# A change to a kernel

A Trainium2 kernel in raw Bass. Each change is traced through the code before it is run; then its result is given, and at the end why.

## The inputs

The reference program's inputs, by name, type and shape:

~~~text
L0_attn_x: float32 [4, 2048, 256]
L0_attn_weight_qkv: float32 [256, 768]
L0_attn_out_w: float32 [256, 256]
L0_attn_out_b: float32 [256]
L0_ffn_W_r: float32 [256, 256]
L0_ffn_W_k: float32 [256, 256]
L0_ffn_W_v: float32 [256, 256]
L0_ffn_mu_r: float32 [256]
L0_ffn_mu_k: float32 [256]
~~~

## The kernel

This version passes the check below. Parts that the changes do not touch are left out, as marked.

~~~python
from contextlib import ExitStack
import concourse.bass as bass
from concourse import mybir
F32 = mybir.dt.float32
F32R = mybir.dt.float32r
F16 = mybir.dt.float16
ALU = mybir.AluOpType
ACT = mybir.ActivationFunctionType
AX = mybir.AxisListType
P = 128
BLK = 512
EPS = 1e-5
LN2 = 0.6931471805599453
def sandwich(nc, x, w_qkv, out_w, out_b, w_r, w_k, w_v, mu_r, mu_k, out):
    NB, N, D = x.shape
    LOW = D // 4
    HALVES = D // P
    NJ = N // BLK
    NT = BLK // P
    NC = N // BLK
    NKT = N // P
    RT = 2
    ROWS = RT * P
# ... lines 24 to 27 left out
    RING = 3
    assert D == 2 * P and N % BLK == 0 and NJ == 4 and NT == 4 and UNITS == 8 and PER == 2 * NJ
    X_EXP = 11
# ... lines 31 to 39 left out
    LOWER = (11, 14)
    FIRST_EXP = (7, 8)
    FIRST_HIGH = (7, 9)
    FIRST_LOWER = (10, 13)
# ... lines 44 to 74 left out
    GATE_NORM = 62
    FINISH = 63
    STORE = 65
# ... lines 78 to 84 stand in the diff
    SLOTS = UNITS * H
    LEFT = H - 8
    TURN_LEFT = H - 5
    KEYS_LEFT = H - 6
    FEED_LEFT = H - 7
    xb = x.rearrange("b (j t p) d -> b j p t d", p=P, t=NT)
# ... lines 91 to 93 left out
    with ctx:
        def sb(name, shape, dt=F32):
            return ctx.enter_context(nc.sbuf_tensor(name, shape, dt))
        def sem(name):
            return ctx.enter_context(nc.semaphore(name))
        def bank(name):
            return ctx.enter_context(nc.psum_tensor(name, [P, BLK], F32))
        ident = sb("ident", [P, P])
        twos = sb("twos", [P, P])
        OUT, KEY, REC, VAL = range(4)
        wt_hi = sb("wt_hi", [P, 4, HALVES, D], F16)
        wt_lo = sb("wt_lo", [P, 4, HALVES, D], F16)
        qk_hi = sb("qk_hi", [P, HALVES, D], F16)
        qk_lo = sb("qk_lo", [P, HALVES, D], F16)
        bias_row = sb("bias_row", [P, D])
        mu = sb("mu", [P, 2, HALVES])
        minus_half = sb("minus_half", [P, NT])
# ... lines 111 to 138 left out
        planes = sb("planes", [P, 2, NKT, 3, P], F16)
        turned = sb("turned", [P, 2, NKT, 3, P], F16)
        pst = sb("pst", [P, 2, NT, 6])
        pmv = sb("pmv", [P, 2, NT, 2])
        pvar = sb("pvar", [P, 2, NT])
        prstd = sb("prstd", [P, 2, NT])
# ... lines 145 to 148 left out
        probs = sb("probs", [P, 2, RT, N])
        p_hi = sb("p_hi", [P, 2, N], F16)
        p_lo = sb("p_lo", [P, 2, N], F16)
# ... lines 152 to 156 left out
        exp_bias = sb("exp_bias", [P, 2])
# ... lines 158 to 195 left out
        S = [bank(f"S{i}") for i in range(RING)]
        Y = [bank(f"Y{i}") for i in range(2)]
        M = [bank(f"M{i}") for i in range(3)]
        QUERY_BANK = TURN_BANK = M[0]
# ... lines 200 to 204 left out
        def pair(ap):
            return ap.rearrange("p (t d) -> p t d", t=2)
# ... lines 207 to 215 left out
        def exp_at(k, first, later):
            for t in range(RT):
                h = at(k, first[t])
                if h == 0:
                    return h, t
                h = at(k, later[t])
                if h is not None and h > 0:
                    return h, t
            return None
        def prep(k, offset):
            for b in range(1, NB):
                for i in range(NJ):
                    if (b - 1) * PER * UNITS + PREP + PREP_EVERY * i + offset == k:
                        return b * NJ + i
            return None
        qk_in = sem("qk_in"); vo_in = sem("vo_in"); w_in = sem("w_in"); vec_in = sem("vec_in")
        ident_zero = sem("ident_zero"); ident_made = sem("ident_made"); consts_made = sem("consts_made")
        w_half_made = sem("w_half_made"); w_rounded = sem("w_rounded"); w_turned = sem("w_turned")
        w_copied = sem("w_copied"); qk_multiplied = sem("qk_multiplied"); out_multiplied = sem("out_multiplied")
# ... lines 235 to 243 left out
        scales_made = sem("scales_made"); feed_part_made = sem("feed_part_made")
        w_hi_made = sem("w_hi_made"); w_lo_made = sem("w_lo_made")
# ... lines 246 to 257 stand in the diff
        res_in = [sem(f"res_in{i}") for i in range(2)]
        stored = [sem(f"stored{i}") for i in range(2)]
# ... lines 260 to 275 left out
        waited = sem("waited")
        stage = f32(pt_hi[:, 1].rearrange("p k q -> p (k q)"))
        stage_qkv = [stage[:, 0:3 * D], stage[:, 3 * D:6 * D]]
        stage_w = f32(pt_lo[:, 1].rearrange("p k q -> p (k q)")).rearrange("p (w h c) -> p w h c", w=4, h=HALVES)
        w_half = rec.rearrange("p t d -> p (t d)").bitcast(F16)[:, 0:3 * D]
        turned_w = res.rearrange("p i t c -> p (i t c)").rearrange("p (w h c) -> p w h c", w=4, h=HALVES)
        QK_COLS, V_COLS = slice(0, 2 * D), slice(2 * D, 3 * D)
        STAGED = (out_w, w_k, w_r, w_v)
        QK_BANK, FOLD_BANK, PEAK_BANK, PEAKS_BANK = Y[1], M[2], M[0], Y[0]
        TURN_BANKS = [S[0], S[1], Y[0], M[1], M[1], Y[1], Y[0]]
        first = [xs[:, 0], xs[:, 1], gate.rearrange("p i t d -> p (i t) d"), att.rearrange("p i t d -> p (i t) d")]
        WEIGHTS = ((REC, TURN_BANKS[5]), (OUT, FOLD_BANK), (KEY, TURN_BANKS[4]), (VAL, relu))
        last_hi = planes[:, 0].rearrange("p k l d -> p (k l d)")[:, 0:NKT * ROWS].rearrange("p (k q) -> p k q", q=ROWS)
        last_lo = turned[:, 0].rearrange("p k l d -> p (k l d)")[:, 0:NKT * ROWS].rearrange("p (k q) -> p k q", q=ROWS)
# ... lines 290 to 292 left out
            return last_lo if h == H - 1 else pt_lo[:, h % 2]
        def keys_bank(h):
# ... lines 295 to 300 stand in the diff
        @block.sync
# ... lines 302 to 326 stand in the diff
                if h == H - 1 and t == 0:
                    sp.wait_ge(pv_done, (NB - 1) * PER)
                if 2 <= h < H - 1 and t == 0:
                    sp.wait_ge(pv_done, h - 1)
# ... lines 331 to 337 stand in the diff
                    sp.wait_ge(xt_made, h)
                sp.wait_ge(mix_hi_made, h + 1)
                sp.wait_ge(mix_lo_made, h + 1)
                sp.dma_start_transpose(mxt.rearrange("p l t e r -> p (l t e) r"),
                                       mx.rearrange("p l t e d -> p (l t e d)")).then_inc(mix_in, 16)
            def load_residual(h):
                if h >= 2:
                    sp.wait_ge(res_made, (h - 1) * RT)
                sp.dma_start(x_res[:, h % 2], xh[h]).then_inc(res_in[h % 2], 16)
            def store(h):
                sp.wait_ge(out_made, (h + 1) * RT)
                sp.dma_start(oh[h], gate[:, h % 2]).then_inc(stored[h % 2], 16)
# ... lines 350 to 370 stand in the diff
                for t in range(RT):
                    if (h := at(k, TURN_P[t])) is not None:
                        turn_high(h, t)
                        turn_low(h, t)
                if (n := prep(k, PREP_TURN)) is not None:
                    turn_planes(n)
# ... lines 377 to 399 left out
            for i in range(2):
                sp.wait_ge(stored[i], H // 2 * 16)
        @block.gpsimd
        def _(pool):
            pool.memset(ident[:, :], 0.0).then_inc(ident_zero, 1)
            pool.memset(minus_half[:, :], -0.5).then_inc(consts_made, 1)
            pool.memset(zeros[:, :], 0.0).then_inc(consts_made, 1)
            pool.wait_ge(ident_zero, 1)
            pool.affine_select(out=ident[:, :], in_=ident[:, :], compare_op=ALU.not_equal, fill=1.0, base=0,
                               pattern=[[-1, P]], channel_multiplier=1).then_inc(ident_made, 1)
# ... lines 410 to 415 stand in the diff
                if n >= NJ + 2:
                    pool.wait_ge(pre_normed, (n - 1) * NT)
                pool.tensor_scalar(pvar[:, i, :], pmv[:, i, :, 1], EPS, 2.0 ** (-2 * X_EXP), ALU.add,
# ... lines 419 to 429 stand in the diff
                pool.tensor_tensor(row_square[:, :], top[:, ROW_0:ROW_0 + 1], top[:, ROW_1:ROW_1 + 1],
                                   ALU.add).then_inc(row_square_made, 1)
                pool.wait_ge(row_square_made, 1)
                pool.tensor_tensor(inv_row[:, :], row_square[:, :], minus_half[:, 0:1], ALU.pow).then_inc(inv_row_made, 1)
                pool.wait_ge(inv_top_made, 1)
                pool.tensor_scalar(bias_row[:, :], bias_row[:, :], inv_top[:, OUT:OUT + 1], 0.0, ALU.mult,
                                   ALU.add).then_inc(bias_scaled, 1)
                pool.tensor_tensor(att_part[:, :], inv_top[:, OUT:OUT + 1], inv_top[:, OUT:OUT + 1],
                                   ALU.mult).then_inc(att_part_made, 1)
                pool.wait_ge(att_part_made, 1)
                for t in range(RT):
                    pool.tensor_scalar(att_eps[:, t:t + 1], att_part[:, :], EPS, 0.0, ALU.mult, ALU.add).then_inc(att_eps_made, 1)
                pool.tensor_scalar(mix_shrink[:, 0:1], top[:, MU:MU + 1], 2.0 ** -MIX_EXP, 0.0, ALU.mult,
                                   ALU.add).then_inc(mix_part_made, 1)
                pool.wait_ge(mix_part_made, 1)
                pool.tensor_tensor(mix_shrink[:, 1:2], mix_shrink[:, 0:1], mix_shrink[:, 0:1], ALU.mult).then_inc(scales_made, 1)
                pool.tensor_tensor(rec_part[:, :], top[:, REC:REC + 1], top[:, MU:MU + 1], ALU.mult).then_inc(parts_made, 1)
                pool.wait_ge(inv_row_made, 1)
                pool.tensor_tensor(key_part[:, :], top[:, KEY:KEY + 1], inv_row[:, :], ALU.mult).then_inc(parts_made, 1)
                pool.tensor_tensor(inv_row_mix[:, :], inv_row[:, :], inv_top[:, MU:MU + 1], ALU.mult).then_inc(parts_made, 1)
                pool.wait_ge(parts_made, 3)
                pool.tensor_scalar(rec_scale[:, :], rec_part[:, :], 2.0 ** (-1 - MIX_EXP - W_EXP), 0.0, ALU.mult,
                                   ALU.add).then_inc(scales_made, 1)
                pool.tensor_scalar(key_scale[:, :], key_part[:, :], 2.0 ** (3 - MIX_EXP - W_EXP), 0.0, ALU.mult,
                                   ALU.add).then_inc(scales_made, 1)
                pool.tensor_tensor(feed_scale[:, 0:1], inv_row_mix[:, :], inv_row_mix[:, :], ALU.mult).then_inc(feed_part_made, 1)
                pool.wait_ge(feed_part_made, 1)
                pool.tensor_tensor(feed_scale[:, 1:2], feed_scale[:, 0:1], inv_top[:, VAL:VAL + 1],
                                   ALU.mult).then_inc(feed_part_made, 1)
                pool.wait_ge(feed_part_made, 2)
                pool.tensor_tensor(feed_scale[:, 0:1], feed_scale[:, 1:2], feed_scale[:, 1:2], ALU.mult).then_inc(feed_part_made, 1)
# ... lines 461 to 519 left out
            def mix_low(h):
# ... lines 521 to 523 left out
                pool.tensor_tensor(mx[:, 1], att[:, h % 2].rearrange("p t (e d) -> p t e d", e=HALVES), mx[:, 0],
                                   ALU.subtract).then_inc(mix_lo_made, 1)
            def mix_in_sum(h):
# ... lines 527 to 531 left out
                pool.tensor_tensor(xt[:, h % 2, :, 1:ROWS + 1].rearrange("p e (t r) -> p t e r", t=RT), mxt[:, 0], mxt[:, 1],
                                   ALU.add).then_inc(xt_made, 1)
            def differences(h):
# ... lines 535 to 539 left out
                pool.tensor_tensor(diff[:, :, :], xt[:, h % 2, :, 1:ROWS + 1], xt[:, h % 2, :, 0:ROWS],
                                   ALU.subtract).then_inc(diff_made, 1)
            def split_low(h, i):
# ... lines 543 to 545 left out
                pool.tensor_tensor(xm_lo[:, i], mixed[:, i], xm_hi[:, i], ALU.subtract).then_inc(xm_lo_made[i], 1)
            def squares_low(h):
# ... lines 548 to 551 left out
                pool.tensor_tensor(sq_lo[:, :, :], square[:, :, :], sq_hi[:, :, :], ALU.subtract).then_inc(sq_lo_made, 1)
            def finish(h):
                if h >= LEFT:
                    pool.wait_ge(out_made, h * RT)
                for t in range(RT):
# ... lines 557 to 567 stand in the diff
            pre_rsqrt(3)
# ... lines 569 to 574 stand in the diff
                    squares_low(h)
                if (h := at(k, GATE_RSQRT)) is not None:
                    gate_rsqrt(h, h + 1)
# ... lines 578 to 591 left out
                if (n := prep(k, PREP_RSQRT)) is not None:
                    pre_rsqrt(n)
# ... lines 594 to 631 left out
        def _(act):
            def copy(out_, in_, scale=1.0):
                return act.activation(out_, in_, ACT.Copy, scale=scale)
            def round_weights(i, cols, loaded, loads):
                act.wait_ge(loaded, loads * 16)
                copy(w_half[:, cols], stage_qkv[0][:, cols]).then_inc(w_half_made, 1)
                act.wait_ge(w_half_made, i + 1)
                copy(stage_qkv[0][:, cols], w_half[:, cols]).then_inc(w_rounded, 1)
            def weight_turned(i, scale=1.0):
                act.wait_ge(w_turned, i + 1)
                copy(turned_w[:, i], pair(TURN_BANKS[i][:, :]), scale).then_inc(w_copied, 1)
# ... lines 643 to 647 left out
            def keep_val():
                act.wait_ge(w_turned, 7)
                copy(relu[:, :, :], pair(TURN_BANKS[6][:, :])).then_inc(val_kept, 1)
# ... lines 651 to 655 left out
            def qk_high():
                act.wait_ge(w_scale_made, 1)
                act.activation(qk_hi[:, :, :], pair(QK_BANK[:, :]), ACT.Identity, scale=w_scale[:, 0:1]).then_inc(qk_hi_made, 1)
            def pre_norm(n):
                i = n % 2
                act.wait_ge(pre_shift_made, n - NJ + 1)
                for t in range(NT):
# ... lines 663 to 675 stand in the diff
                    act.wait_ge(s_done, (h - 1) * UNITS)
                copy(q_hi[:, h % 2], pair(QUERY_BANK[:, :]), 2.0 ** -Q_EXP).then_inc(q_hi_made, 1)
            def exponents(h, t):
# ... lines 679 to 681 left out
                act.activation(probs[:, h % 2, t, :], probs[:, h % 2, t, :], ACT.Exp, bias=exp_bias[:, t:t + 1],
                               scale=kappa[:, 0:1], accum_out=row_sum[:, h % 4, t:t + 1]).then_inc(exp_made, 1)
            def probs_high(h, t):
                act.wait_ge(exp_made, h * RT + t + 1)
                if h >= 1:
                    act.wait_ge(pt_in[t], 32 * h)
                copy(p_hi[:, t, :], probs[:, h % 2, t, :]).then_inc(p_hi_made, 1)
            def attended_high(h):
# ... lines 690 to 692 left out
                copy(y_hi[:, :, :], pair(Y[h % 2][:, :]), 2.0 ** -(P_EXP + X_EXP)).then_inc(y_hi_made, 1)
# ... lines 694 to 717 left out
            def carry(h):
# ... lines 719 to 722 left out
                if (h + 1) % PER == 0:
                    copy(xt[:, (h + 1) % 2, :, 0], zeros[:, :]).then_inc(carried, 1)
                else:
                    copy(xt[:, (h + 1) % 2, :, 0], xt[:, h % 2, :, ROWS]).then_inc(carried, 1)
            def split_high(h, i):
# ... lines 728 to 730 left out
                copy(xm_hi[:, i], mixed[:, i]).then_inc(xm_hi_made[i], 1)
            def receptance(h):
# ... lines 733 to 735 left out
                act.activation(rec[:, :, :], pair(REC_BANK[:, :]), ACT.Tanh,
                               scale=rec_scale[:, 0:1]).then_inc(rec_made, 1)
            def squares(h):
# ... lines 739 to 741 left out
                act.activation(relu[:, :, :], pair(keys_bank(h)[:, :]), ACT.Relu).then_inc(relu_made, 1)
# ... lines 743 to 747 left out
            def gate_norm(h, shifts):
# ... lines 749 to 751 left out
                for t in range(RT):
                    act.activation(gate[:, h % 2, t, :], gate[:, h % 2, t, :], ACT.Identity, bias=gshift[:, t:t + 1],
# ... lines 754 to 768 stand in the diff
                    attended_high(h)
                if (ht := exp_at(k, FIRST_EXP, EXP)) is not None:
                    exponents(*ht)
                if (ht := exp_at(k, FIRST_HIGH, HIGH)) is not None:
                    probs_high(*ht)
# ... lines 774 to 788 left out
                if (h := at(k, Q_HIGH)) is not None and h >= 1:
                    query_high(h)
                if (h := at(k, GATE_NORM)) is not None:
                    gate_norm(h, h + 1)
                if (n := prep(k, PREP_NORM)) is not None:
                    pre_norm(n)
                if (n := prep(k, PREP_HIGH)) is not None:
                    planes_high(n)
# ... lines 797 to 849 left out
            squares(H - 1)
            gate_norm(H - 2, H - 2)
# ... lines 852 to 881 stand in the diff
            def weight_factors():
                dve.wait_ge(peak_summed, 1)
# ... lines 884 to 886 left out
                dve.tensor_scalar(kappa[:, :], w_sum[:, :], SCALE * 2.0 ** -22, None, ALU.mult).then_inc(kappa_made, 1)
                dve.tensor_scalar(minus_kappa[:, :], w_sum[:, :], -SCALE * 2.0 ** -22, None, ALU.mult).then_inc(kappa_made, 1)
                dve.wait_ge(w_inv_made, 1)
                dve.tensor_scalar(w_scale[:, :], w_inv[:, :], 2.0 ** A_EXP, None, ALU.mult).then_inc(w_scale_made, 1)
            def qk_low():
                dve.wait_ge(qk_hi_made, 1)
                dve.scalar_tensor_tensor(out=qk_lo[:, :, :], in0=pair(QK_BANK[:, :]), scalar=w_scale[:, 0:1],
                                         in1=qk_hi[:, :, :], op0=ALU.mult, op1=ALU.subtract).then_inc(qk_lo_made, 1)
            def weight_low(i):
                w, from_ = WEIGHTS[i]
# ... lines 897 to 907 stand in the diff
                dve.tensor_reduce(peaks[:, OUT:OUT + 1], FOLD_BANK[:, :], AX.X, ALU.max,
                                  apply_absolute_value=True).then_inc(peaks_made, 1)
            def diagonal_of_peaks():
# ... lines 911 to 913 left out
                dve.tensor_scalar(peak_diag[:, :], ident[0:PEAKS, 0:PEAKS], peak_of[:, 0:1], None, ALU.mult).then_inc(diag_made, 1)
            def tops():
# ... lines 916 to 918 left out
                dve.tensor_scalar(top[:, MU:MU + 1], top[:, MU:MU + 1], 1.0, None, ALU.add).then_inc(top_made, 1)
# ... lines 920 to 922 left out
                dve.tensor_scalar(weight_scale_of[:, :], inv_top[:, OUT:VAL + 1], 2.0 ** W_EXP, None,
                                  ALU.mult).then_inc(weight_scale_made, 1)
            def query_low(h):
                dve.wait_ge(q_hi_made, h + 1)
                dve.scalar_tensor_tensor(out=q_lo[:, h % 2], in0=pair(QUERY_BANK[:, :]), scalar=2.0 ** -Q_EXP,
                                         in1=q_hi[:, h % 2], op0=ALU.mult, op1=ALU.subtract).then_inc(q_lo_made, 1)
            def score_out(k):
                h, u = divmod(k, UNITS)
# ... lines 931 to 937 stand in the diff
                    row_bias(h, t, k)
            def row_bias(h, t, k):
                n = h * RT + t + 1
                dve.wait_ge(s_copied, k + 1)
                dve.tensor_scalar(max_copy[:, t, :], chunk_max[:, t, :], 1.0, None, ALU.mult, ALU.max,
                                  accum_out=row_max[:, t:t + 1]).then_inc(max_made, 1)
                dve.wait_ge(max_made, n)
                dve.tensor_scalar(exp_bias[:, t:t + 1], row_max[:, t:t + 1], minus_kappa[:, 0:1], P_EXP * LN2,
                                  ALU.mult, ALU.add).then_inc(bias_made, 1)
            def probs_low(h, t):
                dve.wait_ge(p_hi_made, h * RT + t + 1)
                dve.tensor_tensor(p_lo[:, t, :], probs[:, h % 2, t, :], p_hi[:, t, :], ALU.subtract).then_inc(p_lo_made, 1)
            def attended_low(h):
                dve.wait_ge(y_hi_made, h + 1)
                dve.scalar_tensor_tensor(out=y_lo[:, :, :], in0=pair(Y[h % 2][:, :]), scalar=2.0 ** -(P_EXP + X_EXP),
                                         in1=y_hi[:, :, :], op0=ALU.mult, op1=ALU.subtract).then_inc(y_lo_made, 1)
            def inverse_sums(h):
                dve.wait_ge(exp_made, (h + 1) * RT)
                dve.reciprocal(inv_sum[:, h % 4, :], row_sum[:, h % 4, :]).then_inc(inv_made, 1)
            def attention(h):
# ... lines 958 to 963 left out
                for t in range(RT):
                    dve.scalar_tensor_tensor(out=att[:, h % 2, t, :], in0=OUT_BANK[:, t * D:(t + 1) * D],
                                             scalar=inv_sum[:, h % 4, t:t + 1], in1=bias_row[:, :],
                                             op0=ALU.mult, op1=ALU.add).then_inc(att_made, 1)
            def attention_stats(h):
                for t in range(RT):
                    dve.wait_ge(att_made, h * RT + t + 1)
                    dve.bn_stats(ast[:, t, :], att[:, h % 2, t, :]).then_inc(a_stats, 1)
# ... lines 972 to 974 left out
                dve.sem_inc(waited, 1)
# ... lines 976 to 1027 left out
            def differences(h):
# ... lines 1029 to 1032 left out
                dve.tensor_tensor(diff[:, :, :], xt[:, h % 2, :, 1:ROWS + 1], xt[:, h % 2, :, 0:ROWS],
                                   ALU.subtract).then_inc(diff_made, 1)
            def split_low(h, i):
# ... lines 1036 to 1038 left out
                dve.tensor_tensor(xm_lo[:, i], mixed[:, i], xm_hi[:, i], ALU.subtract).then_inc(xm_lo_made[i], 1)
            def squares_low(h):
# ... lines 1041 to 1044 left out
                dve.tensor_tensor(sq_lo[:, :, :], square[:, :, :], sq_hi[:, :, :], ALU.subtract).then_inc(sq_lo_made, 1)
            def finish(h):
                if h >= LEFT:
                    dve.wait_ge(out_made, h * RT)
                for t in range(RT):
                    dve.wait_ge(g_normed, h * RT + t + 1)
                    dve.tensor_tensor(gate[:, h % 2, t, :], gate[:, h % 2, t, :], res[:, h % 4, t, :],
                                       ALU.add).then_inc(out_made, 1)
            def attention_norm(h):
                dve.wait_ge(a_rstd_made, h + 1)
                dve.wait_ge(att_normed, h * RT)
                for t in range(RT):
                    o = att[:, h % 2, t, :]
                    dve.tensor_scalar(o, o, amv[:, t, 0:1], arstd[:, t:t + 1], ALU.subtract, ALU.mult).then_inc(att_normed, 1)
            def gate_norm(h):
                dve.wait_ge(g_rstd_made, h + 1)
                dve.wait_ge(g_normed, h * RT)
# ... lines 1062 to 1092 stand in the diff
                    attention_stats(h)
                if (h := at(k, GATE_STATS)) is not None:
                    gated_stats(h)
# ... lines 1096 to 1100 left out
                if (h := at(k, Q_LOW)) is not None and h >= 1:
                    query_low(h)
                if (h := at(k, INVERT)) is not None:
                    inverse_sums(h)
                if (n := prep(k, PREP_STATS)) is not None:
                    pre_stats_of(n)
# ... lines 1107 to 1112 stand in the diff
                    diagonal_of_peaks()
                if k == TOPS_AT:
                    tops()
# ... lines 1116 to 1122 left out
            probs_low(H - 1, 0)
# ... lines 1124 to 1126 left out
            probs_low(H - 1, 1)
# ... lines 1128 to 1187 left out
        def _(pe):
            def three(out_, a_hi, a_lo, b_hi, b_lo, start, stop):
                pe.matmul(out_, a_hi, b_hi, start=start, stop=False)
                pe.matmul(out_, a_hi, b_lo, start=False, stop=False)
# ... lines 1192 to 1198 stand in the diff
                    cols = slice(m * P, (m + 1) * P)
                    to = pair(QUERY_BANK[:, :])[:, m, :]
                    pe.matmul(to, qk_hi[:, 0, cols], low, start=True, stop=False)
                    pe.matmul(to, qk_lo[:, 0, cols], low, start=False, stop=False)
                    pe.matmul(to, qk_hi[:, 1, cols], high, start=False, stop=False)
                    pe.matmul(to, qk_hi[:, 1, cols], rest, start=False, stop=False)
                    mm = pe.matmul(to, qk_lo[:, 1, cols], high, start=False, stop=True)
                mm.then_inc(q_done, 1)
            def scores(k):
                h, u = divmod(k, UNITS)
# ... lines 1209 to 1212 left out
                if h % PER == 0 and t == 0:
                    pe.wait_ge(xt_in[c], 16 * (b + 1))
                if k >= RING:
                    pe.wait_ge(s_copied, k - RING + 1)
                rows, kts = slice(t * P, (t + 1) * P), slice(c * NT, (c + 1) * NT)
                low, high, rest = (turned[:, b % 2, kts, l, :] for l in range(3))
                to = S[k % RING][:, :]
                pe.matmul(to, q_hi[:, h % 2, 0, rows], low, start=True, stop=False)
                pe.matmul(to, q_lo[:, h % 2, 0, rows], low, start=False, stop=False)
                pe.matmul(to, q_hi[:, h % 2, 1, rows], high, start=False, stop=False)
                pe.matmul(to, q_hi[:, h % 2, 1, rows], rest, start=False, stop=False)
                pe.matmul(to, q_lo[:, h % 2, 1, rows], high, start=False, stop=True).then_inc(s_done, 1)
            def attend(h, kt):
# ... lines 1226 to 1235 left out
                to = pair(Y[h % 2][:, :])
# ... lines 1237 to 1243 left out
                mm = pe.matmul(to[:, 1, :], rest, p_h, start=False, stop=final, skip_group_check=True)
# ... lines 1245 to 1249 left out
            def by_rows(to, a_hi, a_lo, w, done):
                for t in range(RT):
                    rows = slice(t * P, (t + 1) * P)
                    for e in range(HALVES):
                        mm = three(to[:, t * D:(t + 1) * D], a_hi[:, e, rows], a_lo[:, e, rows],
# ... lines 1255 to 1265 left out
            def turn_mix_in(h):
# ... lines 1267 to 1269 left out
                for e in range(HALVES):
                    for t in range(RT):
                        mm = pe.transpose(TURN_BANK[:, e * ROWS + t * P:e * ROWS + (t + 1) * P],
                                          att[:, h % 2, t, e * P:(e + 1) * P], ident[:, :])
                mm.then_inc(mix_in_turned, 1)
# ... lines 1275 to 1281 left out
            def mix_keys(h, projects_begun):
# ... lines 1283 to 1288 left out
                for m in range(HALVES):
                    cols = slice(m * P, (m + 1) * P)
                    for e in range(HALVES):
                        mm = three(pair(keys_bank(h)[:, :])[:, m, :], wt_hi[:, KEY, e, cols], wt_lo[:, KEY, e, cols],
                                   xm_hi[:, 1, e, :], xm_lo[:, 1, e, :], e == 0, e == HALVES - 1)
                mm.then_inc(key_done, 1)
            def feed(h):
# ... lines 1296 to 1299 left out
                else:
                    pe.wait_ge(rec_made, h + 1)
# ... lines 1302 to 1313 stand in the diff
                    for h in range(HALVES):
                        mm = pe.matmul(to[:, e * D:(e + 1) * D], turned_w[:, a, h, e * P:(e + 1) * P],
# ... lines 1316 to 1330 stand in the diff
                scores(k)
                for v in range(UNITS):
                    if (h := at(k, VALUES + v)) is not None:
# ... lines 1334 to 1340 left out
                if (h := at(k, FEED)) is not None:
                    feed(h)
# ... lines 1343 to 1348 stand in the diff
                    pe.wait_ge(w_in, (len(STAGED) - 1) * 16)
                    for i in range(4, 7):
                        turn_weight(i)
                if k == PEAKS_TURN_AT:
# ... lines 1353 to 1355 left out
                    pe.transpose(PEAKS_BANK[0:PEAKS, 0:P], peaks[:, :], ident[:, :]).then_inc(peaks_turned, 1)
# ... lines 1357 to 1414 left out
~~~

## The check

Each version is built for the chip and then run in the instruction-level simulator with its race detector on. The run must end, and the outputs must be finite and agree with the reference within bounds. A version can fail by a data race, a semaphore race, a deadlock, NaN or inf, wrong values, a read of memory that it has not written, or a refusal by the build. The simulator fills memory that was never written with NaN and refuses most reads of bytes that still belong to an earlier tile. The race detector takes semaphore waits and drains, with what follows from them, as order. Queue order serves between TensorE's matmuls and transposes, except in the row-tile case below; on another engine it does not order a compute instruction's write after an earlier compute instruction's read, whatever the distance. It also counts as data races, when nothing orders them, two engines on one PSUM bank and 32-partition quadrant, reads included; two matmuls from different row tiles of one tiling mode into one bank and quadrant; and two Pool instructions in which different Q7 cores both read or both write the same 16 partitions, the cores being counted from each operand's start partition. A wait on an engine's compute instruction covers its earlier compute instructions. Most reads of SBUF or PSUM bytes last written under another tensor's name are refused, padding included.

## Change 1, to the kernel above

~~~diff
--- before.py
+++ after.py
@@ -78,7 +78,11 @@
     QUERY = -6
     Q_HIGH = -5
     Q_LOW = -3
-    PREP, PREP_EVERY = 20, 12
+    NORMS_AT = (0, 1)
+    V_AT = 1
+    WEIGHT_PEAKS_AT = 4
+    FIRST_LOW = 2
+    PREP, PREP_EVERY = 23, 11
     PREP_LOAD, PREP_STATS, PREP_RSQRT, PREP_NORM, PREP_HIGH, PREP_LOWER, PREP_TURN = -8, 0, 1, 2, 4, 5, 6
     FOLD_AT, WEIGHTS_AT, VAL_AT, PEAKS_AT, PEAKS_TURN_AT, DIAGONAL_AT, SPREAD_AT, TOPS_AT = 3, 5, 6, 8, 11, 12, 15, 16
     W_HIGH_AT, W_LOW_AT = (17, 19), (18, 20)
@@ -246,12 +250,14 @@
         x_in = [sem(f"x_in{i}") for i in range(NJ)]
         pre_stats = sem("pre_stats"); pre_moments = sem("pre_moments"); pre_eps = sem("pre_eps")
         pre_rstd = sem("pre_rstd"); pre_normed = sem("pre_normed")
+        half_in = sem("half_in"); half_eps = sem("half_eps"); half_rstd = sem("half_rstd"); half_hi_made = sem("half_hi_made")
+        half_lo_made = sem("half_lo_made"); half_turned_in = sem("half_turned_in")
         pre_turned = sem("pre_turned"); pre_shift_made = sem("pre_shift_made")
         plane_hi_made = sem("plane_hi_made"); plane_lo_made = sem("plane_lo_made")
         xt_in = [sem(f"xt_in{i}") for i in range(NC)]
         q_done = sem("q_done"); q_hi_made = sem("q_hi_made"); q_lo_made = sem("q_lo_made")
         s_done = sem("s_done"); s_copied = sem("s_copied"); max_made = sem("max_made"); bias_made = sem("bias_made")
-        exp_made = sem("exp_made"); p_hi_made = sem("p_hi_made"); p_lo_made = sem("p_lo_made")
+        exp_made = sem("exp_made"); p_hi_made = sem("p_hi_made"); p_lo_made = sem("p_lo_made"); p_lo_first = sem("p_lo_first")
         pt_in = [sem(f"pt_in{i}") for i in range(RT)]
         pv_done = sem("pv_done"); y_hi_made = sem("y_hi_made"); y_lo_made = sem("y_lo_made")
         inv_made = sem("inv_made"); o_done = sem("o_done"); att_made = sem("att_made")
@@ -295,6 +301,10 @@
             return KEYS_LEFT_BANK if h >= KEYS_LEFT else KEY_BANK
         def feed_bank(h):
             return FEED_LEFT_BANK if h >= FEED_LEFT else FEED_BANK
+        def low_made(h, t):
+            if h < FIRST_LOW and t == 0:
+                return p_lo_first, h + 1
+            return p_lo_made, h * RT + t + 1 - min(h + 1 if t == 1 else h, FIRST_LOW)
         def rows_of(n):
             return first[n] if n < NJ else xs[:, n % 2]
         block = ctx.enter_context(nc.Block())
@@ -302,25 +312,31 @@
         def _(sp):
             def load_x(n):
                 b, i = divmod(n, NJ)
-                to, done = rows_of(n), x_in[n % NJ]
-                sp.dma_start(to[:, :, 0:LOW], xb[b, i, :, :, D - LOW:D]).then_inc(done, 16)
-                sp.dma_start(to[:, :, LOW:2 * LOW], xb[b, i, :, :, 0:LOW]).then_inc(done, 16)
-                sp.dma_start(to[:, :, 2 * LOW:D], xb[b, i, :, :, LOW:D - LOW]).then_inc(done, 16)
+                sp.dma_start(rows_of(n)[:, :, :], xb[b, i]).then_inc(x_in[i], 16)
+            def load_half(a, done):
+                sp.dma_start(rows_of(0)[:, a * RT:(a + 1) * RT, :], xb[0, 0, :, a * RT:(a + 1) * RT, :]).then_inc(done, 16)
             def reload_x(n):
-                sp.wait_ge(plane_lo_made, NJ if n < NJ + 2 else n - 1)
+                sp.wait_ge(plane_lo_made, NJ - 1 if n < NJ + 2 else n - 2)
                 load_x(n)
             def load_qkv(cols, done):
-                sp.dma_start(stage_qkv[0][0:LOW, cols], w_qkv[D - LOW:D, cols]).then_inc(done, 16)
-                sp.dma_start(stage_qkv[0][LOW:P, cols], w_qkv[0:LOW, cols]).then_inc(done, 16)
+                sp.dma_start(stage_qkv[0][0:LOW, cols], w_qkv[0:LOW, cols]).then_inc(done, 16)
+                sp.dma_start(stage_qkv[0][LOW:P, cols], w_qkv[D - LOW:D, cols]).then_inc(done, 16)
                 sp.dma_start(stage_qkv[1][:, cols], w_qkv[LOW:D - LOW, cols]).then_inc(done, 16)
             def turn_planes(n):
                 b, i = divmod(n, NJ)
                 kts = slice(i * NT, (i + 1) * NT)
                 if b >= 2 and i == 0:
                     sp.wait_ge(s_done, (b - 1) * PER * UNITS)
-                sp.wait_ge(plane_lo_made, n + 1)
+                sp.wait_ge(plane_lo_made, n)
+                sp.wait_ge(plane_hi_made, 2 * n)
                 sp.dma_start_transpose(turned[:, b % 2, kts].rearrange("p k l t -> p (k l) t"),
                                        planes[:, b % 2, kts].rearrange("p k l d -> p (k l d)")).then_inc(xt_in[i], 16)
+            def turn_half(a, done):
+                kts = slice(a * RT, (a + 1) * RT)
+                sp.wait_ge(half_lo_made, a + 1)
+                sp.wait_ge(half_hi_made, 2 * (a + 1))
+                sp.dma_start_transpose(turned[:, 0, kts].rearrange("p k l t -> p (k l) t"),
+                                       planes[:, 0, kts].rearrange("p k l d -> p (k l d)")).then_inc(done, 16)
             def turn_high(h, t):
                 if h == 1 and t == 0:
                     sp.wait_ge(w_turned, 7)
@@ -331,7 +347,7 @@
                 sp.wait_ge(p_hi_made, h * RT + t + 1)
                 sp.dma_start_transpose(turned_high(h)[:, :, t * P:(t + 1) * P], p_hi[:, t, :]).then_inc(pt_in[t], 16)
             def turn_low(h, t):
-                sp.wait_ge(p_lo_made, h * RT + t + 1)
+                sp.wait_ge(*low_made(h, t))
                 sp.dma_start_transpose(turned_low(h)[:, :, t * P:(t + 1) * P], p_lo[:, t, :]).then_inc(pt_in[t], 16)
             def turn_mix(h):
                 if h >= 1:
@@ -350,21 +366,25 @@
             def load_weight(i):
                 sp.dma_start(stage_w[:, i], STAGED[i].rearrange("(h p) c -> p h c", p=P)).then_inc(vo_in if i == 0 else w_in, 16)
             load_qkv(QK_COLS, qk_in)
-            for n in range(NJ):
-                load_x(n)
+            load_half(0, half_in)
+            load_half(1, x_in[0])
+            load_x(1)
+            load_x(2)
+            turn_half(0, half_turned_in)
+            load_x(3)
+            turn_half(1, xt_in[0])
             load_qkv(V_COLS, vo_in)
             load_weight(0)
-            turn_planes(0)
             load_weight(1)
-            turn_planes(1)
             load_weight(2)
             load_weight(3)
+            turn_planes(1)
+            for i, m in enumerate((mu_r, mu_k)):
+                for h in range(HALVES):
+                    sp.dma_start(mu[:, i, h:h + 1], m[h * P:(h + 1) * P].rearrange("(p a) -> p a", a=1)).then_inc(vec_in, 16)
             turn_planes(2)
             turn_planes(3)
             sp.dma_start(bias_row[:, :], out_b.rearrange("(a n) -> a n", a=1).broadcast_to([P, D])).then_inc(vec_in, 16)
-            for i, m in enumerate((mu_r, mu_k)):
-                for h in range(HALVES):
-                    sp.dma_start(mu[:, i, h:h + 1], m[h * P:(h + 1) * P].rearrange("(p a) -> p a", a=1)).then_inc(vec_in, 16)
             for k in range(SLOTS):
                 if (h := at(k, TURN_MIX)) is not None:
                     turn_mix(h)
@@ -410,6 +430,13 @@
             pool.memset(twos[:, :], 2.0).then_inc(ident_made, 1)
             pool.memset(xt[:, 0, :, 0:1], 0.0).then_inc(carried, 1)
             pool.wait_ge(consts_made, 2)
+            def half_rsqrt(a):
+                tiles = slice(a * RT, (a + 1) * RT)
+                pool.wait_ge(pre_moments, (a + 1) * RT)
+                pool.tensor_scalar(pvar[:, 0, tiles], pmv[:, 0, tiles, 1], EPS, 2.0 ** (-2 * X_EXP), ALU.add,
+                                   ALU.mult).then_inc(half_eps, 1)
+                pool.wait_ge(half_eps, a + 1)
+                pool.tensor_tensor(prstd[:, 0, tiles], pvar[:, 0, tiles], minus_half[:, 0:RT], ALU.pow).then_inc(half_rstd, 1)
             def pre_rsqrt(n):
                 i = n % 2
                 pool.wait_ge(pre_moments, (n + 1) * NT)
@@ -419,11 +446,11 @@
                                    ALU.mult).then_inc(pre_eps, 1)
                 if n >= NJ:
                     pool.tensor_scalar(pminus[:, i, :], pmv[:, i, :, 0], -1.0, 0.0, ALU.mult, ALU.add).then_inc(pre_turned, 1)
-                pool.wait_ge(pre_eps, n + 1)
+                pool.wait_ge(pre_eps, n)
                 pool.tensor_tensor(prstd[:, i, :], pvar[:, i, :], minus_half[:, :], ALU.pow).then_inc(pre_rstd, 1)
                 if n >= NJ:
                     pool.wait_ge(pre_turned, n - NJ + 1)
-                    pool.wait_ge(pre_rstd, n + 1)
+                    pool.wait_ge(pre_rstd, n)
                     pool.tensor_tensor(pshift[:, i, :], pminus[:, i, :], prstd[:, i, :], ALU.mult).then_inc(pre_shift_made, 1)
             def scales():
                 pool.wait_ge(top_made, 1)
@@ -557,11 +584,15 @@
                     pool.wait_ge(g_normed, h * RT + t + 1)
                     pool.tensor_tensor(gate[:, h % 2, t, :], gate[:, h % 2, t, :], res[:, h % 4, t, :],
                                        ALU.add).then_inc(out_made, 1)
+            def probs_low(h, t):
+                pool.wait_ge(p_hi_made, h * RT + t + 1)
+                pool.tensor_tensor(p_lo[:, t, :], probs[:, h % 2, t, :], p_hi[:, t, :], ALU.subtract).then_inc(p_lo_first, 1)
             def planes_low(n):
-                pool.wait_ge(plane_hi_made, n + 1)
-                pool.tensor_tensor(planes[:, 0, n * NT:(n + 1) * NT, 2, :], rows_of(n)[:, :, P:D],
+                pool.wait_ge(plane_hi_made, 2 * n)
+                pool.tensor_tensor(planes[:, 0, n * NT:(n + 1) * NT, 2, :], rows_of(n)[:, :, LOW:D - LOW],
                                    planes[:, 0, n * NT:(n + 1) * NT, 1, :], ALU.subtract).then_inc(plane_lo_made, 1)
-            pre_rsqrt(0)
+            half_rsqrt(0)
+            half_rsqrt(1)
             pre_rsqrt(1)
             pre_rsqrt(2)
             planes_low(1)
@@ -569,6 +600,8 @@
             planes_low(2)
             planes_low(3)
             for k in range(SLOTS):
+                if (ht := exp_at(k, FIRST_LOWER, LOWER)) is not None and ht[1] == 0 and ht[0] < FIRST_LOW:
+                    probs_low(*ht)
                 if k == TOPS_AT + 1:
                     scales()
                 if (h := at(k, SQUARE_LOW)) is not None:
@@ -663,13 +696,21 @@
                     o = rows_of(n)[:, t, :]
                     act.activation(o, o, ACT.Identity, bias=pshift[:, i, t:t + 1],
                                    scale=prstd[:, i, t:t + 1]).then_inc(pre_normed, 1)
+            def copy_high(n, tiles, done):
+                b, i = divmod(n, NJ)
+                to, rows = planes[:, b % 2, i * NT + tiles.start:i * NT + tiles.stop], rows_of(n)[:, tiles]
+                copy(to[:, :, 0].rearrange("p t (s c) -> p t s c", s=2),
+                     rows.rearrange("p t (s c) -> p t s c", c=LOW)[:, :, 0:4:3]).then_inc(done, 1)
+                copy(to[:, :, 1], rows[:, :, LOW:D - LOW]).then_inc(done, 1)
+            def half_high(a):
+                act.wait_ge(pre_normed, (a + 1) * RT)
+                copy_high(0, slice(a * RT, (a + 1) * RT), half_hi_made)
             def planes_high(n):
                 b, i = divmod(n, NJ)
                 if b >= 2 and i == 0:
                     act.wait_ge(pv_done, (b - 1) * PER)
                 act.wait_ge(pre_normed, (n + 1) * NT)
-                copy(planes[:, b % 2, i * NT:(i + 1) * NT, 0:2, :],
-                     rows_of(n).rearrange("p t (l d) -> p t l d", l=2)).then_inc(plane_hi_made, 1)
+                copy_high(n, slice(0, NT), plane_hi_made)
             def query_high(h):
                 act.wait_ge(q_done, h + 1)
                 if h >= 2:
@@ -754,15 +795,15 @@
                                    scale=grstd[:, t:t + 1]).then_inc(g_normed, 1)
             round_weights(0, QK_COLS, qk_in, 3)
             weight_turned(0)
-            weight_turned(1)
-            planes_high(0)
+            half_high(0)
+            half_high(1)
             qk_high()
+            query_high(0)
+            planes_high(1)
             round_weights(1, V_COLS, vo_in, 4)
-            planes_high(1)
+            planes_high(2)
             weight_turned(2)
-            query_high(0)
             weight_turned(3)
-            planes_high(2)
             planes_high(3)
             for k in range(SLOTS):
                 if (h := at(k, Y_HIGH)) is not None:
@@ -852,30 +893,54 @@
             receptance(H - 1)
         @block.vector
         def _(dve):
-            def pre_stats_of(n):
+            def stats_of(n, tiles):
+                for t in tiles:
+                    dve.bn_stats(pst[:, n % 2, t, :], rows_of(n)[:, t, :]).then_inc(pre_stats, 1)
+            def moments_of(n, tiles):
+                dve.wait_ge(pre_stats, n * NT + tiles.stop)
+                dve.sem_inc(waited, 1)
+                for t in tiles:
+                    dve.bn_aggr(pmv[:, n % 2, t, :], pst[:, n % 2, t, :]).then_inc(pre_moments, 1)
+            def norm_of(n, tiles):
                 i = n % 2
-                dve.wait_ge(x_in[n % NJ], (n // NJ + 1) * 48)
-                for t in range(NT):
-                    dve.bn_stats(pst[:, i, t, :], rows_of(n)[:, t, :]).then_inc(pre_stats, 1)
-            def pre_moments_of(n):
-                i = n % 2
-                dve.wait_ge(pre_stats, (n + 1) * NT)
-                dve.sem_inc(waited, 1)
-                for t in range(NT):
-                    dve.bn_aggr(pmv[:, i, t, :], pst[:, i, t, :]).then_inc(pre_moments, 1)
-            def pre_norm(n):
-                i = n % 2
-                dve.wait_ge(pre_rstd, n + 1)
-                for t in range(NT):
+                for t in tiles:
                     o = rows_of(n)[:, t, :]
                     dve.tensor_scalar(o, o, pmv[:, i, t, 0:1], prstd[:, i, t:t + 1],
                                       ALU.subtract, ALU.mult).then_inc(pre_normed, 1)
+            def half(a):
+                return range(a * RT, (a + 1) * RT)
+            def half_stats(a):
+                if a == 0:
+                    dve.wait_ge(half_in, 16)
+                else:
+                    dve.wait_ge(x_in[0], 16)
+                stats_of(0, half(a))
+                moments_of(0, half(a))
+            def half_norm(a):
+                dve.wait_ge(half_rstd, a + 1)
+                norm_of(0, half(a))
+            def half_low(a):
+                kts = slice(a * RT, (a + 1) * RT)
+                dve.wait_ge(half_hi_made, 2 * (a + 1))
+                dve.tensor_tensor(planes[:, 0, kts, 2, :], rows_of(0)[:, kts, LOW:D - LOW], planes[:, 0, kts, 1, :],
+                                  ALU.subtract).then_inc(half_lo_made, 1)
+            def pre_stats_of(n):
+                dve.wait_ge(x_in[n % NJ], (n // NJ + 1) * 16)
+                stats_of(n, range(NT))
+            def pre_moments_of(n):
+                moments_of(n, range(NT))
+            def pre_norm(n):
+                dve.wait_ge(pre_rstd, n)
+                norm_of(n, range(NT))
             def planes_low(n):
                 b, i = divmod(n, NJ)
                 kts = slice(i * NT, (i + 1) * NT)
-                dve.wait_ge(plane_hi_made, n + 1)
-                dve.tensor_tensor(planes[:, b % 2, kts, 2, :], rows_of(n)[:, :, P:D], planes[:, b % 2, kts, 1, :],
+                dve.wait_ge(plane_hi_made, 2 * n)
+                dve.tensor_tensor(planes[:, b % 2, kts, 2, :], rows_of(n)[:, :, LOW:D - LOW], planes[:, b % 2, kts, 1, :],
                                   ALU.subtract).then_inc(plane_lo_made, 1)
+            def weight_turned(i):
+                dve.wait_ge(w_turned, i + 1)
+                dve.tensor_scalar(turned_w[:, i], pair(TURN_BANKS[i][:, :]), 1.0, None, ALU.mult).then_inc(w_copied, 1)
             def weight_scale():
                 dve.wait_ge(qk_multiplied, 1)
                 dve.tensor_reduce(w_peak[:, :], QK_BANK[:, :], AX.X, ALU.max, apply_absolute_value=True).then_inc(peak_made, 1)
@@ -897,11 +962,12 @@
                 dve.wait_ge(w_hi_made, i + 1)
                 dve.scalar_tensor_tensor(out=wt_lo[:, w], in0=folded(from_), scalar=weight_scale_of[:, w:w + 1],
                                          in1=wt_hi[:, w], op0=ALU.mult, op1=ALU.subtract).then_inc(w_lo_made, 1)
-            def peaks_of():
+            def weight_peaks():
                 dve.wait_ge(w_in, (len(STAGED) - 1) * 16)
-                dve.wait_ge(vec_in, (1 + 2 * HALVES) * 16)
                 dve.tensor_reduce(peaks[:, KEY:VAL + 1], stage_w[:, KEY:VAL + 1].rearrange("p w h c -> p w (h c)"), AX.X,
                                   ALU.max, apply_absolute_value=True).then_inc(peaks_made, 1)
+            def peaks_of():
+                dve.wait_ge(vec_in, (1 + 2 * HALVES) * 16)
                 dve.tensor_reduce(peaks[:, MU:MU + 1], mu.rearrange("p i h -> p (i h)"), AX.X, ALU.max,
                                   apply_absolute_value=True).then_inc(peaks_made, 1)
                 dve.wait_ge(out_multiplied, 1)
@@ -931,7 +997,7 @@
                 t, c = unit(h, u)
                 dve.wait_ge(s_done, k + 1)
                 if c == 0 and h >= 2:
-                    dve.wait_ge(p_lo_made, (h - 2) * RT + t + 1)
+                    dve.wait_ge(*low_made(h - 2, t))
                 dve.tensor_scalar(probs[:, h % 2, t, c * BLK:(c + 1) * BLK], S[k % RING][:, :], 1.0, None, ALU.mult, ALU.max,
                                   accum_out=chunk_max[:, t, c:c + 1]).then_inc(s_copied, 1)
                 if c == NC - 1:
@@ -1062,31 +1128,38 @@
                 for t in range(RT):
                     o = gate[:, h % 2, t, :]
                     dve.tensor_scalar(o, o, gmv[:, t, 0:1], grstd[:, t:t + 1], ALU.subtract, ALU.mult).then_inc(g_normed, 1)
-            pre_stats_of(0)
-            pre_moments_of(0)
-            pre_stats_of(1)
-            pre_norm(0)
+            half_stats(0)
+            weight_turned(1)
+            half_stats(1)
+            half_norm(0)
+            dve.wait_ge(x_in[1], 16)
+            stats_of(1, half(0))
+            half_low(0)
+            half_norm(1)
             weight_scale()
-            planes_low(0)
+            half_low(1)
             weight_factors()
+            stats_of(1, half(1))
+            qk_low()
             pre_moments_of(1)
             pre_stats_of(2)
-            qk_low()
             pre_norm(1)
+            query_low(0)
             pre_moments_of(2)
             pre_stats_of(3)
-            pre_norm(2)
-            pre_moments_of(3)
-            query_low(0)
-            pre_norm(3)
             dve.wait_ge(kappa_made, 2)
             for k in range(SLOTS):
                 score_out(k)
+                if k == NORMS_AT[0]:
+                    pre_norm(2)
+                    pre_moments_of(3)
+                if k == NORMS_AT[1]:
+                    pre_norm(3)
                 if (h := at(k, Y_LOW)) is not None:
                     attended_low(h)
                 if (h := at(k, GATE)) is not None:
                     gated(h)
-                if (ht := exp_at(k, FIRST_LOWER, LOWER)) is not None:
+                if (ht := exp_at(k, FIRST_LOWER, LOWER)) is not None and (ht[1] > 0 or ht[0] >= FIRST_LOW):
                     probs_low(*ht)
                 if (h := at(k, ATTEND)) is not None:
                     attention(h)
@@ -1107,6 +1180,8 @@
                     pre_moments_of(n)
                 if (n := prep(k, PREP_LOWER)) is not None:
                     planes_low(n)
+                if k == WEIGHT_PEAKS_AT:
+                    weight_peaks()
                 if k == PEAKS_AT:
                     peaks_of()
                 if k == DIAGONAL_AT:
@@ -1192,7 +1267,10 @@
                 return pe.matmul(out_, a_lo, b_hi, start=False, stop=stop)
             def queries(h):
                 b, i = divmod(h, PER)
-                pe.wait_ge(xt_in[i // 2], 16 * (b + 1))
+                if h == 0:
+                    pe.wait_ge(half_turned_in, 16)
+                else:
+                    pe.wait_ge(xt_in[i // 2], 16 * (b + 1))
                 kts = slice(i * RT, (i + 1) * RT)
                 low, high, rest = (turned[:, b % 2, kts, l, :] for l in range(3))
                 for m in range(HALVES):
@@ -1302,12 +1380,14 @@
                 by_rows(feed_bank(h), sq_hi, sq_lo, VAL, val_done)
             sources = [[stage_qkv[e][:, w * D:(w + 1) * D] for e in range(HALVES)] for w in range(3)]
             sources += [[stage_w[:, w, e] for e in range(HALVES)] for w in range(4)]
+            def turn_part(i, e):
+                for h in range(HALVES):
+                    mm = pe.transpose(TURN_BANKS[i][:, h * D + e * P:h * D + (e + 1) * P],
+                                      sources[i][e][:, h * P:(h + 1) * P], ident[:, :])
+                return mm
             def turn_weight(i):
-                for h in range(HALVES):
-                    for e in range(HALVES):
-                        mm = pe.transpose(TURN_BANKS[i][:, h * D + e * P:h * D + (e + 1) * P],
-                                          sources[i][e][:, h * P:(h + 1) * P], ident[:, :])
-                mm.then_inc(w_turned, 1)
+                turn_part(i, 1)
+                turn_part(i, 0).then_inc(w_turned, 1)
             def multiply_weights(a, b, to, done):
                 pe.wait_ge(w_copied, b + 1)
                 for e in range(HALVES):
@@ -1316,15 +1396,15 @@
                                        turned_w[:, b, h, :], start=h == 0, stop=h == HALVES - 1)
                 mm.then_inc(done, 1)
             pe.wait_ge(ident_made, 2)
+            pe.wait_ge(qk_in, 3 * 16)
+            turn_part(0, 1)
+            turn_part(1, 1)
             pe.wait_ge(w_rounded, 1)
-            turn_weight(0)
-            turn_weight(1)
+            turn_part(0, 0).then_inc(w_turned, 1)
+            turn_part(1, 0).then_inc(w_turned, 1)
             multiply_weights(0, 1, QK_BANK, qk_multiplied)
             pe.wait_ge(peak_made, 1)
             pe.matmul(PEAK_BANK[:, 0:1], twos[:, :], w_peak[:, :], start=True, stop=True).then_inc(peak_summed, 1)
-            pe.wait_ge(w_rounded, 2)
-            turn_weight(2)
-            turn_weight(3)
             pe.wait_ge(qk_lo_made, 1)
             queries(0)
             for k in range(SLOTS):
@@ -1343,6 +1423,10 @@
                 if (h := at(k, QUERY)) is not None and h >= 1:
                     pe.wait_ge(q_lo_made, h)
                     queries(h)
+                if k == V_AT:
+                    pe.wait_ge(w_rounded, 2)
+                    turn_weight(2)
+                    turn_weight(3)
                 if k == FOLD_AT:
                     multiply_weights(2, 3, FOLD_BANK, out_multiplied)
                 if k == WEIGHTS_AT:
~~~

### Trace

1. Hunks in order.
 - Constants: PREP 20,12 becomes 23,11; NORMS_AT, V_AT, WEIGHT_PEAKS_AT, FIRST_LOW are added.
 - Semaphores: `half_*` and `p_lo_first` are new.
 - `low_made` maps (h,t) to a semaphore and a value.
 - SP: x loads become one DMA of 16; x tile 0 goes in two halves; w_qkv rows are reordered; `turn_half` is new; waits are renumbered; mu loads go before the bias.
 - Pool: `half_rsqrt`, `probs_low`, `planes_low` with new columns.
 - ACT: `copy_high` makes two copies; the prologue is reordered.
 - DVE: half stats, norm and low; `weight_turned(1)`; pre_norm(2), pre_norm(3) and moments(3) go into slots 0 and 1; `weight_peaks` goes to slot 4.
 - PE: `queries(0)` waits on `half_turned_in`; `turn_part`; weights 2 and 3 are turned at slot 1.

2. Layout. Does the new column order agree between x and w_qkv? D=256, LOW=64. `rows...c=LOW)[:, :, 0:4:3]` takes blocks 0 and 3, columns 0:64 and 192:256, as plane 0. `stage_qkv[0][0:LOW] <- w_qkv[0:LOW]` and `[LOW:P] <- w_qkv[D - LOW:D]` match it. Plane 1 is 64:192 on both sides, and the remainder uses `LOW:D - LOW`. Only stage 0 is rounded, and only plane 0 lacks a remainder. Source and destination of the copy are [128,T,2,64]. The values agree.

3. x counts. `half_in` gets 16; `x_in[0]` gets 16 from half 1, then 32 from tile 4, and `pre_stats_of(4)` waits (1+1)*16=32. Reload of tile 4 waits `plane_lo_made` 3 (tiles 1 to 3, on Pool). Does that cover tile 0's reads, whose low part is on DVE? SP has already waited `half_lo_made` 2 and `half_hi_made` 4 in `turn_half(1)`, and DVE's half_low follows the norms and stats. Covered. Tile 6 waits 4 = planes 1..4; tile 7 waits 5. Both are right.

4. Plane counts. `plane_hi_made` gains 2 per tile from tile 1, so tile n ends at 2n; Pool, DVE and SP wait 2n. `plane_lo_made` ends tile n at n. Could DVE's tile 4 increment come before Pool's third? Tile 4's load is issued only after 3. No ambiguity.

5. DVE scratch reuse; same-engine write-after-read needs a wait.
 - `pst[:,0]` is rewritten by tile 2 after bn_aggr(0): half_norm(1) waited `half_rstd` 2, which Pool gives after `pre_moments` 4.
 - `pst[:,1]` by tile 3: pre_norm(1) waited `pre_rstd` 1, after `pre_moments` 8.
 - `pmv[:,0]` by moments(2): it waits `pre_stats` 12, whose last stats instruction is queued behind half_norm(1), and a wait on an engine's compute instruction covers its earlier compute instructions.
 - `pmv[:,1]` by moments(3): it waits `pre_stats` 16; stats(3) is queued after pre_norm(1). Closed.

 Stats counts: 2, 4, then 6 and 8 for tile 1; the waits are n*4+stop: 2, 4, 8, 12, 16.

6. Pool scratch. pre_rsqrt(2) rewrites `pvar[:,0]` and `prstd[:,0]`. Its `pre_moments` 12 follows on DVE the waits on `half_rstd` 2 and the norms that read prstd. pre_rsqrt(3) at 16 follows pre_norm(1). `pre_eps` and `pre_rstd` start at tile 1, so waits at n fit; for n=4 that is 4 and `pre_shift_made` 1. Operands are SBUF only, starting at partition 0.

7. Weights. `w_copied` is raised by ACT (0) and DVE (1). Can ACT's weight 2 stand in for weight 1? It needs `w_turned` 3, issued at PE slot 1 after `multiply_weights` waited `w_copied` 2. No. S[0] and S[1] are rewritten by scores only after that wait. `turn_part(.,1)` reads stage 1 after `qk_in` 48; part 0 after `w_rounded`. At slot 1 weights 2 and 3 go to Y[0] and M[1]; FOLD_AT 3 waits `w_copied` 4 before weight 4 reuses M[1]. V data is covered by `w_rounded` 2, behind `vo_in` 64.

8. Is there a cycle in the prologue?
 - ACT: round(0), weight 0, half_high(0) on `pre_normed` 2, half_high(1) on 4, qk_high, query_high(0), planes_high(1), round(1), planes_high(2).
 - DVE reaches half_low(1) from half_high(1), then weight_factors, which frees qk_high, then qk_low.
 - PE queries(0) needs `qk_lo_made` and `half_turned_in`; SP's turn_half(0) needs half_lo 1 and half_hi 2 only.
 - query_low(0) frees scores(0). DVE slot 0 then does norm(2), needing pre_rsqrt(2) after moments(2): already done.
 - scores(1), at worst on tile 1, needs planes_low(1), behind pre_rsqrt(2): free. The order inside `unit` is left out; if another tile came first, the wait would differ.
 - PE slot 1 turns weights after round(1), which precedes planes_high(2). norm(3) at slot 1 needs moments(3) and pre_rsqrt(3): done at slot 0.
 - planes_high(3) sits behind weight 3, which slot 1 frees. No cycle in printed lines.

9. xt_in. queries(0) reads key tiles 0:2, written by turn_half(0). scores on chunk 0 waits `xt_in[0]` 16, turn_half(1), and PE holds the other half from `half_turned_in`. queries(1) waits 16; batch 1 waits 32 = turn_half(1)+tile 4. The transposes are one SP stream, so the two-stream corruption the Trainium skill's DMA page warns of does not arise.

10. probs_low. `low_made`: (0,0)->first 1; (0,1)->made 1; (1,0)->first 2; (1,1)->made 2; (2,0)->4+1-2=3; (2,1)->4. DVE issues exactly those others. Is p_lo[:,0] overwritten while a DMA reads it? `p_hi_made` for h waits `pt_in[t]` 32*h, both transposes. score_out(16) waits `p_lo_first` 1 before rewriting probs.

11. turn_low(1,0) writes pt_lo[:,1], which is `stage_w`, and now waits Pool instead of DVE. Does that lose the order with `weight_peaks` on DVE at slot 4? `p_lo_first` 2 follows `p_hi_made` 3, exponents(1,0) and a `bias_made` raised by DVE in head 1, slot 8 or later. Ordered. PE's reads are covered by `w_turned` 7 in turn_high(1,0).

12. Peaks: `w_in` 48 guards three loads; `vec_in` 80 still guards mu. PREP: tile 7 turns at 23+33+6=62, as 20+36+6 before; tile 6 loads at 37, after low(4) at 28.

13. Attention buffers: pre_norm(3) writes att at slot 1 and Pool reads it in planes_low(3); scores on tile 3 need that plane, so attention(0) comes later. No fault found. The riskiest access is step 11's overwrite of `stage_w`, closed by `bias_made` behind `p_lo_first`. The forecast is a pass, with the remaining doubt in unprinted waits.

Verdict before the run: it passes the check (chance of passing: 80 in 100).

### Result

The version failed with a data race.

~~~text
RaceCondition: Single-core race (core 0)
WRITE(exp_bias) without proper synchronization with prior op READ(exp_bias) which is Activation instruction #24, but this WRITE is only synchronized with Activation instructions through #20.
Prior Instruction I-2510 : ACT Activation wait:S[bias_made]>=1 out=[dt.float32@probs_set:[[8192, 128], [1, 2048]], dt.float32@row_sum_set:[[8, 128], [1, 1]]] in=[dt.float32@probs_set:[[8192, 128], [1, 2048]], dt.float32@exp_bias_set:[[2, 128], [1, 1]], dt.float32@kappa_set:[[1, 128], [1, 1]], 0] func=ActivationFunctionType.Exp  update:S[exp_made]++1
Current Instruction I-4279 : DVE TensorScalarPtr wait:S[max_made]>=3 out=[dt.float32@exp_bias_set:[[2, 128], [1, 1]]] in=[dt.float32@row_max_set:[[2, 128], [1, 1]], dt.float32@minus_kappa_set:[[1, 128], [1, 1]], 10.39720770839918] op0=AluOpType.mult reverse0=False op1=AluOpType.add reverse1=False apply_transpose=False is_tensor_scalar_addr=False is_scalar_tensor_tensor=False is_tensor_tensor_scan=False negate_second_output=False  update:S[bias_made]++1
~~~

## Trying a fix

DVE writes `exp_bias` after `max_made` 3. In `row_bias`, n = h * RT + t + 1 = 3 means head 1, row tile 0. The prior op, Activation #24 waiting for `bias_made` 1, is the Exp of `exponents(0, 0)`, which reads the same column; DVE knows Activation only through #20. Before the change, DVE ran `probs_low(0, 0)` at FIRST_LOWER slot 10 and waited there for `p_hi_made` 1, which follows that Exp. The write likely falls at slot 11, since `unit` is left out. The condition `ht[0] >= FIRST_LOW` moves that call, and its wait, to Pool; `row_bias` waits only for DVE's own semaphores. With one `exp_bias` column per row tile, a repair must order each write after the previous head's Exp. Waiting in `row_bias` covers both columns and every head, whichever engine subtracts.

~~~diff
--- before.py
+++ after.py
@@ -1008,4 +1008,6 @@
                 dve.tensor_scalar(max_copy[:, t, :], chunk_max[:, t, :], 1.0, None, ALU.mult, ALU.max,
                                   accum_out=row_max[:, t:t + 1]).then_inc(max_made, 1)
+                if h >= 1:
+                    dve.wait_ge(exp_made, n - RT)
                 dve.wait_ge(max_made, n)
                 dve.tensor_scalar(exp_bias[:, t:t + 1], row_max[:, t:t + 1], minus_kappa[:, 0:1], P_EXP * LN2,
~~~

For head 1, tile 0 the wait is `exp_made` 1, raised by the very Exp that reads the column; n - RT gives the matching count for every later head and tile. All its increments come from ACT in order. No new cycle is expected, because the passing kernel already needed each Exp before the overwrite. The remaining risk is another access in left-out lines that leaned on DVE's moved `p_hi_made` wait and that this first report hid. Chance of passing: 82 in 100.

The patched version passed the check.

The run confirms that the added `exp_made` wait removes the race, and it exposes no second fault; the patched version was not run on a chip. The patch cures the fault and leaves the first low parts on Pool. The overlap it gives up includes DVE overwriting a bias column before the previous head's Exp has read it, which was the hazard itself. The slot 11 placement was a guess at the left-out `unit`. No run tested the wait for tile 1 or later heads alone.

## Why change 1 failed

The rule is the check's: a write on one engine after a read of the same bytes on another needs order by semaphore waits or drains, with what follows from them. `exp_bias` is `[P, 2]`, indexed by t alone, so each head overwrites the previous head's column. Only DVE's wait inside `probs_low` had protected the first reuse. The Trainium skill's overview calls unsynchronised engine access to the same memory a real hazard, so a late Exp on a chip could take the wrong bias (not run).

The trace in hindsight. Step 10 left out the deciding question. It confirmed, rightly, that "DVE issues exactly those others" and checked `p_lo` and `probs`, but it looked only at buffers that the moved `probs_low` itself reads or writes. It did not list what DVE lost with it: the waits on `p_hi_made` 1 and 3, and through `probs_high` the order after `exp_made`.

Printed code showed the danger. `row_bias` writes `exp_bias` with only `s_copied` and `max_made` waits, and `score_out` applies `low_made` only for `h >= 2`. Even at h = 2 that wait names head 0, so it does not itself cover `exponents(1, 0)`.

Step 11 followed `p_lo_first` back through `exponents(1, 0)` to `bias_made`, which runs from DVE to ACT; the reverse direction, ACT's read before DVE's next write, was never asked. Step 13's "No fault found" fell with it. The patched version supplies that reverse order in `row_bias`, where the write stands.

To carry over. When an operation moves to another engine, list every wait the old engine loses and check which later reads and writes, including those of buffers the operation never touches, relied on it. Here that was a bias column reused by every head.
